# A change to a kernel

A Trainium2 kernel in raw Bass. Each change is traced through the code before it is run; then its result is given, and at the end why.

## The inputs

The reference program's inputs, by name, type and shape:

~~~text
L0_attn_x: float32 [2, 1024, 256]
L0_attn_W_kv_down: float32 [256, 64]
L0_attn_W_k_nope: float32 [64, 512]
L0_attn_W_k_rope: float32 [64, 256]
L0_attn_W_v: float32 [64, 512]
L0_attn_W_q_down: float32 [256, 192]
L0_attn_W_q_nope: float32 [192, 2048]
L0_attn_W_q_rope: float32 [192, 1024]
L0_attn_W_o: float32 [2048, 256]
L0_ffn_w1: float32 [1024, 256]
L0_ffn_b1: float32 [1024]
L0_ffn_w2: float32 [256, 1024]
L0_ffn_b2: float32 [256]
~~~

## The kernel

This version passes the check below. Parts that the changes do not touch are left out, as marked.

~~~python
from contextlib import ExitStack
import concourse.bass as bass
from concourse import mybir
P = 128
B, T, D = 2, 1024, 256
H, HKV = 16, 4
ROPE, NOPE, VD = 64, 128, 128
LAT, QR = 64, 192
INNER = 1024
LN_EPS, Q_EPS, QMAX = 1e-5, 1e-8, 127.0
SCALE = float(ROPE + NOPE) ** -0.5
MAGIC = 12582912.0
MASKED = -1e30
LOWEST = -3e38
N = B * T
NT = T // P
TT = N // P
RES = 4
OUT_AT = {4: 0, 6: 1, 8: 2, 10: 3}
DVE_QUANT = {(0, 1), (1, 1)}
FFN_ORDER = [(1, c) for c in (2, 3, 4, 5, 6, 7, 0, 1)] + [(0, c) for c in range(8)]
FFN_BANKS = (0, 2, 5)
HALVES = (1, 0)
QUARTERS = tuple(2 * h + k for h in HALVES for k in range(2))
REP = H // HKV
STEPS = B * REP
CH = 512
VC = LAT + 1
F32, F32R, F16, BF16, U32 = (mybir.dt.float32, mybir.dt.float32r, mybir.dt.float16, mybir.dt.bfloat16,
                             mybir.dt.uint32)
ALU, ACT, AX = mybir.AluOpType, mybir.ActivationFunctionType, mybir.AxisListType
def score_chunks():
    chunks = []
    for j in range(NT):
        q, left = j * P, T - j * P
        while left:
            w = left if left <= CH else (CH if left - CH >= 2 * P else left - 2 * P)
            chunks.append((j, q - P, 2 * P, P) if w == P else (j, q, w, w))
            q, left = q + w, left - w
    return chunks
KEY_BANKS = ((0, 1), (2, 5))
WVO_BANKS = (0, 1, 2, 6)
FT_BANKS = (6, 6, 6, 6, 0, 1, 2, 5)
CHUNKS = score_chunks()
NC = len(CHUNKS)
ENDS = [max(c for c, x in enumerate(CHUNKS) if x[0] == j) + 1 for j in range(NT)]
SBANKS, PFRING, PRING = 3, 4, 4
assert NC % SBANKS == 0 and NC % PFRING == 0 and NT % PRING == 0
MAX_UNITS = [[(7, 0)], [(6, 0)], [(5, 0)], [(4, 0)], [(3, 0), (2, CH)], [(1, 0), (0, CH)]]
NU = len(MAX_UNITS)
USES = NU + 1
MAX_SLOT = {0: (1, 2), 1: (1, 3), 2: (1, 4), 3: (1, 5), 5: (1, 6), 6: (2, 0), 7: (2, 1)}
assert [u for _, u in sorted((m * -NT + slot, u) for slot, (m, u) in MAX_SLOT.items())] == list(range(USES))
QHI_SLOT = 4
MISC = [
    [(2, "turn", 0), (3, "turn", 1), (5, "query", 0), (6, "query", 1)],
    [(0, "out", 0), (1, "out", 1), (2, "out", 2), (3, "out", 3), (5, "query", 0), (6, "query", 1)],
    [(2, "turn", 0), (3, "turn", 1), (5, "query", 0), (6, "query", 1)],
    [(5, "query", 0), (6, "query", 1)],
]
MISC_TURN = B * sum(len(m) for m in MISC)
MISC_BASE = 6
def misc_index(s, kind, k):
    n = sum(len(MISC[t % REP]) for t in range(s))
    return n + [x[1:] for x in MISC[s % REP]].index((kind, k))
def build(nc, x, w_kv_down, w_k_nope, w_k_rope, w_v, w_q_down, w_q_nope, w_q_rope, w_o, w1, b1, w2, b2,
          cos_rows, sin_rows, out):
    with ExitStack() as ctx:
        def sb(name, shape, dt, where=ctx):
            return where.enter_context(nc.sbuf_tensor(name, shape, dt))
        def sem(name):
            return ctx.enter_context(nc.semaphore(name))
        wq_dram = nc.dram_tensor("wq_split", [H, P, 4 * P], F32).ap()
        kr_dram = nc.dram_tensor("k_rotated", [B, HKV, ROPE, 2, T], F32).ap()
# ... lines 75 to 91 left out
        qx_t = ffn_t[:, 0:2 * N].rearrange("p (k n) -> p k n", k=2)
        w1_t = ffn_t[:, 2 * N:2 * N + 2 * INNER].rearrange("p (k n) -> p k n", k=2)
        w2_t = ffn_t[:, 2 * N + 2 * INNER:2 * N + 4 * INNER].rearrange("p (t n) -> p t n", n=D)
        wo_sb = ffn_t[:, :].bitcast(F32).rearrange("p (h n) -> p h n", n=D)
        small = sb("small", [P, 256], F32)
        sm = {}
        at = 0
        for name, w in (("mean_var", 2 * TT), ("var_eps", TT), ("rstd", TT), ("half", 4), ("rsx", 1), ("rw1s", 8), ("rw2s", 2), ("rkpow", 1), ("rsh", 1), ("tick", 1), ("xall", 1), ("sx", 1), ("w1s", 8),
                        ("w2s", 2), ("s1", 8), ("b1", 8), ("kmax", 2), ("kpow", 1), ("hmax", 16), ("hrow", 1),
                        ("hall", 1), ("sh", 1), ("mcol", 2 * NT), ("recip", 8), ("xrow", 1), ("gelu", 1), ("xmax", 4)):
            sm[name] = small[:, at:at + w]
            at += w
        assert at <= 256
        bnst = sb("bnst", [P, 4, 6], F32)
        m_cast = sb("m_cast", [NT, 2, P], BF16)
        m_row = [sb(f"m_row{i}", [2, T], BF16) for i in range(2)]
        psum = ctx.enter_context(nc.psum_tensor("psum", [P, 8 * CH], F32))
        bank = [psum[:, i * CH:(i + 1) * CH] for i in range(8)]
        score, pmax, head, misc = bank[0:3], psum[:, 3 * CH:5 * CH], bank[5:7], bank[7]
        prep = ExitStack()
        ctx.enter_context(prep)
# ... lines 113 to 133 left out
        w1_sb, w2_sb = (w[:, :, :, :].bitcast(F32).rearrange("p h k m -> p (h k m)").rearrange("p (t n) -> p t n", t=t)
                        for w, t in zip(w_split, (INNER // P, D // P)))
        w1q = wqr_a[:, :, :].rearrange("p h r -> p (h r)").bitcast(BF16).rearrange("p (t d) -> p t d", d=D)
        w2q = wqr_r[:, :, :].rearrange("p h r -> p (h r)").bitcast(BF16).rearrange("p (t d) -> p t d", d=INNER)
        xq = kv_f[:, :].bitcast(BF16).rearrange("p (t d) -> p t d", d=D)
        prep.close()
        att = ExitStack()
        ctx.enter_context(att)
        wq = [sb(f"wq{i}", [P, 4, P], F32R, att) for i in range(REP)]
        q_raw = [sb(f"q_raw{i}", [P, T], F32, att) for i in range(2)]
        q_swap = sb("q_swap", [ROPE, T], F32, att)
        q_lo = [sb(f"q_lo{i}", [P, T], F32R, att) for i in range(2)]
        junk = sb("junk", [P, T], BF16, att)
        q_hi = [sb(f"q_hi{i}", [P, T], F32R, att) for i in range(4)]
        p_full = [sb(f"p_full{i}", [P, CH], F32, att) for i in range(PFRING)]
        p_hi = [sb(f"p_hi{i}", [P, T], F16, att) for i in range(PRING)]
        p_lo = [sb(f"p_lo{i}", [P, T], F16, att) for i in range(PRING)]
        o_norm = sb("o_norm", [P, NT, 2 * LAT], F32, att)
        o_hi = [sb(f"o_hi{i}", [P, T], F32R, att) for i in range(2)]
        o_lo = [sb(f"o_lo{i}", [P, T], F32R, att) for i in range(2)]
        att.close()
        ffn = ExitStack()
        ctx.enter_context(ffn)
        hid = sb("hid", [P, 2, INNER // P, T], F32, ffn)
        s2_row = sb("s2_row", [P, 2, D], F32, ffn)
        b2_row = sb("b2_row", [P, 2, D], F32, ffn)
        dg = sb("dg", [P, 2, P], F32, ffn)
        hq = sb("hq", [P, INNER // P, CH], BF16, ffn)
        hq2 = sb("hq2", [P, INNER // P, CH], BF16, ffn)
        res = [sb(f"res{i}", [P, 2, D], F32, ffn) for i in range(RES)]
        hqs = [hq, hq2]
        names = """wd_in wk_in wkr_in wqr_in tab_in wo_in w12_in b1_in acc_in b2_in
            consts var_done rstd_done pool_half ones_set xn_done dve_step xt_psum xt_hi_done xt_lo_done wd_split
            down_psum down_hi down_lo wkr_split wt_psum wt_copied wqt_psum wqt_copied wqk_psum wqk_hi wqk_lo
            wqr_hi wqr_lo kr_psum kr_ab kr_sum kr_hi kr_lo kv_pow kvt_psum kvt_hi kvt_lo wvo_psum wvo_hi_done
            wvo_lo_done xpart_done xmax_done xall_done x_rounded xq_done w_scaled w_rounded w1q_done w2q_done ft_psum ft_copied
            prep_pe prep_act prep_dve prep_pool prep_sp fill_p fill_o
            score_done exp_done lo_done pv_done head_read max_done max_read misc_full misc_used
            rotated pool_step qhi_done qlo_done o_hi_done m_split m_cast_done m_row_in norm_step
            att_pool att_sp f_quant_dve
            f_psum f_gelu f_max f_hrow f_hall f_step f_att f_bias f_round f_quant f_out f_mul f_res f_s2 f_dg f_dgps""".split()
        S = {n: sem(n) for n in names}
# ... lines 176 to 185 left out
        NPART = 4
        PT = TT // NPART
        def q_of(m):
            return (m % STEPS) // REP, m % REP
        def hid_quarter(i):
            t = QUARTERS[i]
            return hid[:, t // 2, :, (t % 2) * CH:(t % 2 + 1) * CH]
        @block.sync
        def _(sp):
            def load_x(t):
                sp.dma_start(acc[:, t * PT:(t + 1) * PT, :], x_tok[:, t * PT:(t + 1) * PT, :]).then_inc(x_parts[t], 16)
            def load_wqn(g):
                c = slice(g * REP * NOPE, (g + 1) * REP * NOPE)
                sp.dma_start(wqn_a[g % 2][:, :], w_q_nope[0:P, c]).then_inc(wqn_in[g % 2], 16)
                sp.dma_start(wqn_r[g % 2][:, :], w_q_nope[P:QR, c]).then_inc(wqn_in[g % 2], 16)
# ... lines 201 to 215 left out
            def load_wq(r):
                sp.dma_start(wq[r][:, :, :].bitcast(F32), wq_dram[r].rearrange("p (k m) -> p k m", k=4)).then_inc(wq_in[r], 16)
# ... lines 218 to 241 left out
            def store_keys(n):
                gp, t = n // 4, n % 4
                b, cb = t // 2, slice(t % 2 * CH, (t % 2 + 1) * CH)
                sp.wait_ge(S["kr_hi"], n + 1)
                sp.wait_ge(S["kr_lo"], n + 1)
                sp.dma_start(kr_dram[b, 2 * gp:2 * gp + 2, :, :, cb].rearrange("g r k t -> (g r) k t"),
                             k_split[n % 2][:, :, :].bitcast(F32)).then_inc(kr_stored[n % 2], 16)
# ... lines 249 to 260 left out
            def row_of_maxima(n, s):
                sp.wait_ge(S["m_cast_done"], n + 1)
                for k in range(2):
                    sp.dma_start(m_row[s % 2][k:k + 1, :], m_cast[:, k, :]).then_inc(S["m_row_in"], 16)
# ... lines 265 to 268 left out
            with sp.Fori(0, HKV) as g:
                nxt = (g + 1) % HKV
                for s in range(STEPS):
# ... lines 272 to 277 left out
                    if s % REP == REP - 1:
                        b = s // REP
                        sp.wait_ge(S["score_done"], NC * STEPS * g + NC * (s + 1))
                        src = kr_dram[b].rearrange("g r k t -> g k r t")
                        for k, dst in enumerate((k_hi[b], k_lo[b])):
                            sp.dma_start(dst[0:ROPE, :].bitcast(F32), src[bass.ds(nxt, 1), k, :, :]
                                         .rearrange("g r t -> (g r) t")).then_inc(kr_in[b], 16)
            sp.wait_ge(S["m_row_in"], 32 * (HKV * STEPS + 1))
            for r in range(REP):
                sp.wait_ge(wq_in[r], 16 * (HKV + 1))
            for b in range(B):
                sp.wait_ge(kr_in[b], 32 * (HKV + 1))
            sp.sem_inc(S["att_sp"], 1)
            sp.wait_ge(S["pv_done"], NT * STEPS * HKV + PRING)
            for k in range(2):
                sp.dma_start(b2_row[:, k, :], b2.rearrange("(a n) -> a n", a=1).broadcast_to([P, D])).then_inc(S["b2_in"], 16)
# ... lines 294 to 300 left out
        def _(pool):
# ... lines 302 to 317 left out
            def weight_low(g):
                hs, ws = slice(g * REP, (g + 1) * REP), w_split[g % 2]
                pool.wait_ge(S["wqr_hi"], 2 * (g + 1))
                for k, w in enumerate((wqr_a, wqr_r)):
                    pool.tensor_tensor(ws[:, :, 2 * k + 1, 0:ROPE], w[:, hs, :], ws[:, :, 2 * k, 0:ROPE], ALU.subtract)\
                        .then_inc(S["wqr_lo"], 1)
# ... lines 324 to 333 left out
            def keys_low(n):
                pool.wait_ge(S["kr_hi"], n + 1)
                pool.tensor_tensor(k_split[n % 2][:, 1, :], kt_a[n % 2][:, :], k_split[n % 2][:, 0, :], ALU.subtract)\
                    .then_inc(S["kr_lo"], 1)
                pool.wait_ge(S["kr_lo"], n + 1)
# ... lines 339 to 342 left out
            HR = ROPE // 2
            def rotate(n, s, used):
                raw = q_raw[s % 2]
                pool.wait_ge(S["misc_used"], used)
                pool.tensor_tensor(q_swap[0:HR, :], raw[HR:ROPE, :], sin_sb[HR:ROPE, :], ALU.mult)\
                    .then_inc(S["pool_step"], 1)
# ... lines 349 to 358 left out
            def query_low(n, s):
                pool.wait_ge(S["qhi_done"], n + 1)
                pool.tensor_tensor(q_lo[s % 2][:, :], q_raw[s % 2][:, :], q_hi[s % 4][:, :], ALU.subtract)\
                    .then_inc(S["qlo_done"], 1)
                pool.wait_ge(S["qlo_done"], n + 1)
# ... lines 364 to 379 left out
            with pool.Fori(0, HKV) as g:
                for s in range(STEPS):
                    rotate(STEPS * g + s + 3, s + 3,
                           MISC_TURN * g + (MISC_BASE + misc_index(s, "query", 1) + 1))
                    pool.wait_ge(S["score_done"], NC * STEPS * g + NC * (s + 1))
                    query_low(STEPS * g + s + 2, s + 2)
            pool.wait_ge(S["qlo_done"], HKV * STEPS + 2)
            pool.sem_inc(S["att_pool"], 1)
            pool.wait_ge(S["b2_in"], 32)
# ... lines 389 to 404 left out
        def _(act):
# ... lines 406 to 412 left out
            def xt(t):
                for k in range(2):
                    act.wait_ge(S["xt_psum"], 2 * t + k + 1)
                    if t >= 2:
                        act.wait_ge(S["down_psum"], 2 * (t - 1))
                    act.activation(xt_hi[t % 2][:, k, :], bank[2 * (t % 2) + k], ACT.Copy)\
                       .then_inc(S["xt_hi_done"], 1)
            def down(t):
                b, c, cb = t // 2, slice(t * CH, (t + 1) * CH), slice(t % 2 * CH, (t % 2 + 1) * CH)
                ranks, rest = bank[2 * (t % 2)], bank[2 * (t % 2) + 1]
                act.wait_ge(S["down_psum"], 2 * t + 1)
                act.activation(qc_hi[:, c], ranks, ACT.Copy).then_inc(S["down_hi"], 1)
                act.wait_ge(S["down_psum"], 2 * t + 2)
                act.activation(qc_rest[0:LAT, c], rest[0:LAT, :], ACT.Copy).then_inc(S["down_hi"], 1)
                act.activation(k_hi[b][LAT:P, cb], rest[LAT:P, :], ACT.Copy).then_inc(S["down_hi"], 1)
                act.activation(kv_f[LAT:P, c], rest[LAT:P, :], ACT.Copy).then_inc(S["down_hi"], 1)
            def weight_turned(g):
                if g:
                    act.wait_ge(S["wqk_psum"], g)
                for k in range(2):
                    act.wait_ge(S["wqt_psum"], 2 * g + k + 1)
                    act.activation(wqn_t[:, 2 * k:2 * k + 2, :],
                                   bank[4 + k][:, 0:2 * QR].rearrange("p (h q) -> p h q", q=QR), ACT.Copy)\
                       .then_inc(S["wqt_copied"], 1)
# ... lines 437 to 463 left out
            def keys_high(n):
                act.wait_ge(S["kr_sum"], n + 1)
                act.activation(k_split[n % 2][:, 0, :], kt_a[n % 2][:, :], ACT.Copy).then_inc(S["kr_hi"], 1)
            def query(n, s, idx, k):
                act.wait_ge(S["misc_full"], idx + 1)
                if k == 0 and n is not None:
                    act.wait_ge(S["qlo_done"], n - 1)
                act.activation(q_raw[s % 2][:, k * CH:(k + 1) * CH], misc[:, :], ACT.Copy).then_inc(S["misc_used"], 1)
            def query_high(n, s):
                act.wait_ge(S["rotated"], n + 1)
                act.activation(q_hi[s % 4][:, :], q_raw[s % 2][:, :], ACT.Copy).then_inc(S["qhi_done"], 1)
            def both_chunks(m):
                for k in range(2):
                    query(m if m == 2 else None, m, 2 * m + k, k)
            def turned_integers(i):
                act.wait_ge(S["ft_psum"], i + 1)
                src = bank[FT_BANKS[i]].bitcast(BF16)
                if i < 4:
                    dst = qx_t[:, i // 2, (i % 2) * T:(i % 2 + 1) * T]
                elif i < 6:
                    dst = w1_t[:, i - 4, :]
                else:
                    dst, src = w2_t[:, 4 * (i - 6):4 * (i - 5), :], src.rearrange("p (t n) -> p t n", n=D)
                act.activation(dst, src, ACT.Copy).then_inc(S["ft_copied"], 1)
            def weight_integers(k, w, q, name, tiles):
                act.wait_ge(S["w_scaled"], 1)
                for t in range(tiles):
                    ins = act.activation(w[:, t, :], w[:, t, :], ACT.Copy, scale=sm["rw1s" if k == 0 else "rw2s"][:, t:t + 1],
                                         bias=MAGIC)
                ins.then_inc(S["w_rounded"], 1)
                act.wait_ge(S["wqr_lo"], 2 * HKV)
                act.wait_ge(S["w_rounded"], k + 1)
                act.activation(q, w, ACT.Copy, bias=-MAGIC).then_inc(S[name], 1)
# ... lines 497 to 505 left out
            for k in range(4):
                act.wait_ge(S["wvo_psum"], k + 1)
                act.activation(wvo_hi[:, 2 + 2 * k:4 + 2 * k, :], bank[WVO_BANKS[k]].rearrange("p (h n) -> p h n", n=D),
                               ACT.Copy, scale=sm["kpow"]).then_inc(S["wvo_hi_done"], 1)
            weight_integers(0, w1_sb, w1q, "w1q_done", INNER // P)
            act.wait_ge(S["x_rounded"], 1)
            act.activation(xq, acc[:, :, :], ACT.Copy, bias=-MAGIC).then_inc(S["xq_done"], 1)
# ... lines 513 to 520 left out
            act.wait_ge(S["ft_copied"], 8)
            act.sem_inc(S["prep_act"], 1)
            act.sem_inc(S["exp_done"], SBANKS)
            for s in ("prep_pe", "prep_dve", "prep_pool", "prep_sp"):
                act.wait_ge(S[s], 1)
            def turn_high(pair, k, idx):
                act.wait_ge(S["misc_full"], idx + 1)
                act.activation(o_hi[pair][:, k * CH:(k + 1) * CH], misc[:, :], ACT.Copy).then_inc(S["o_hi_done"], 1)
            with act.Fori(0, HKV) as g:
                for s in range(STEPS):
                    n = STEPS * g + s
                    for j in range(NT):
                        for c in range(ENDS[j - 1] if j else 0, ENDS[j]):
                            _, q0, w, used = CHUNKS[c]
                            src = score[c % SBANKS][:, w - used:w]
                            o = q0 + w - used - j * P
                            act.wait_ge(S["score_done"], NC * n + (c + 1))
                            if c == (ENDS[j - 1] if j else 0):
                                act.wait_ge(S["pv_done"], NT * n + (j + 1))
                            act.activation(p_hi[j % PRING][:, o:o + used], src, ACT.Exp, scale=SCALE)
                            act.wait_ge(S["lo_done"], NC * n + (c + 1))
                            act.activation(p_full[c % PFRING][:, 0:used], src, ACT.Exp, scale=SCALE)\
                               .then_inc(S["exp_done"], 1)
                        for slot, kind, k in MISC[s % REP]:
                            if slot != j:
                                continue
                            idx = MISC_TURN * g + (MISC_BASE + misc_index(s, kind, k))
                            if kind == "query":
                                query(n + 3, s + 3, idx, k)
                            elif kind == "turn":
                                turn_high(1 if s % REP == 0 else 0, k, idx)
                        if j == QHI_SLOT:
                            query_high(n + 2, s + 2)
            act.activation(sm["gelu"], sm["half"][:, 0:1], ACT.Gelu)
            act.wait_ge(S["b1_in"], 16)
            for i in range(16):
# ... lines 557 to 562 left out
                act.activation(hid[:, half, c, :], psum[:, first:first + 2 * CH], ACT.Gelu,
                               scale=sm["s1"][:, c:c + 1], bias=sm["b1"][:, c:c + 1]).then_inc(S["f_gelu"], 1)
                if i < 2:
                    turn_high(1, i, MISC_TURN * HKV + MISC_BASE + i)
            for t in range(4):
                for hf in range(2):
                    if (t, hf) in DVE_QUANT:
                        continue
                    act.wait_ge(S["f_round"], 2 * t + hf + 1)
                    if t >= 2 and hf == 0:
                        act.wait_ge(S["f_out"], 2 * (t - 1))
                    cs = slice(4 * hf, 4 * hf + 4)
# ... lines 575 to 577 left out
        def _(dve):
            step = [0]
            def chained(ins):
                step[0] += 1
                ins.then_inc(S["dve_step"], 1)
                dve.wait_ge(S["dve_step"], step[0])
            mv = sm["mean_var"].rearrange("p (t k) -> p t k", k=2)
            def statistics(t):
                dve.wait_ge(x_parts[t], 16)
                for i in range(PT):
                    ins = dve.bn_stats(bnst[:, i, :], acc[:, PT * t + i, :])
                chained(ins)
                for i in range(PT):
                    ins = dve.bn_aggr(mv[:, PT * t + i, :], bnst[:, i, :])
                chained(ins)
                dve.tensor_scalar(sm["var_eps"][:, PT * t:PT * t + PT], mv[:, PT * t:PT * t + PT, 1], LN_EPS, None,
                                  ALU.add).then_inc(S["var_done"], 1)
            def layernorm(t):
                dve.wait_ge(S["rstd_done"], t + 1)
                for i in range(PT):
                    k = PT * t + i
                    ins = dve.tensor_scalar(acc[:, k, :], acc[:, k, :], mv[:, k, 0:1], sm["rstd"][:, k:k + 1],
                                            ALU.subtract, ALU.mult)
                ins.then_inc(S["xn_done"], 1)
            def swapped_key_weights():
                dve.wait_ge(S["wkr_in"], 16)
                halves = wkr[LAT:P, 0:2, :].rearrange("p k (g a r) -> p k g a r", g=HKV, a=2)
                for a in range(2):
                    ins = dve.tensor_scalar(halves[:, 1, :, a, :], halves[:, 0, :, 1 - a, :], -1.0, None, ALU.mult)
                    if a == 0:
                        chained(ins)
                ins.then_inc(S["wkr_split"], 1)
            def xt_low(t):
                for k in range(2):
                    dve.wait_ge(S["xt_hi_done"], 2 * t + k + 1)
                    dve.tensor_tensor(xt_lo[t % 2][:, k, :], bank[2 * (t % 2) + k], xt_hi[t % 2][:, k, :], ALU.subtract)\
                       .then_inc(S["xt_lo_done"], 1)
            def down_low(t):
                b, c, cb = t // 2, slice(t * CH, (t + 1) * CH), slice(t % 2 * CH, (t % 2 + 1) * CH)
                ranks, rest = bank[2 * (t % 2)], bank[2 * (t % 2) + 1]
                dve.wait_ge(S["down_hi"], 4 * t + 1)
                dve.tensor_tensor(qc_lo[:, c], ranks, qc_hi[:, c], ALU.subtract).then_inc(S["down_lo"], 1)
                dve.wait_ge(S["down_hi"], 4 * t + 4)
                dve.tensor_tensor(qc_rest[LAT:P, c], rest[0:LAT, :], qc_rest[0:LAT, c], ALU.subtract)\
                   .then_inc(S["down_lo"], 1)
                dve.tensor_tensor(k_lo[b][LAT:P, cb], rest[LAT:P, :], k_hi[b][LAT:P, cb], ALU.subtract)\
                   .then_inc(S["down_lo"], 1)
            def weight_low(g):
                ws = w_split[g % 2]
                dve.wait_ge(S["wqk_hi"], 3 * (g + 1))
                pk = bank[6].rearrange("p (k h l) -> p k h l", k=2, l=LAT)
                dve.tensor_tensor(ws[:, :, 1, ROPE:P], pk[:, 0], ws[:, :, 0, ROPE:P], ALU.subtract)\
                   .then_inc(S["wqk_lo"], 1)
                for o in (0, LAT):
                    dve.tensor_tensor(ws[o:o + LAT, :, 3, ROPE:P], pk[0:LAT, 1], ws[o:o + LAT, :, 2, ROPE:P],
                                      ALU.subtract).then_inc(S["wqk_lo"], 1)
# ... lines 634 to 638 left out
            def largest(t):
                dve.wait_ge(S["xn_done"], t + 1)
                dve.tensor_reduce(sm["xmax"][:, t:t + 1], acc[:, PT * t:PT * t + PT, :].rearrange("p t d -> p (t d)"),
                                  AX.X, ALU.max, apply_absolute_value=True).then_inc(S["xpart_done"], 1)
# ... lines 643 to 669 left out
            def keys_products(n):
                cb = slice(n % 2 * CH, (n % 2 + 1) * CH)
                dve.wait_ge(S["kr_psum"], n + 1)
                if n >= 2:
                    dve.wait_ge(S["kr_lo"], n - 1)
                dve.tensor_tensor(kt_a[n % 2][:, :], bank[KEY_BANKS[n % 2][0]], cos_sb[:, cb], ALU.mult).then_inc(S["kr_ab"], 1)
                if n >= 1:
                    dve.wait_ge(S["kr_sum"], n)
                dve.tensor_tensor(kt_b[:, :], bank[KEY_BANKS[n % 2][1]], sin_sb[:, cb], ALU.mult).then_inc(S["kr_ab"], 1)
            def latent_powers():
                chained(dve.tensor_reduce(sm["kmax"][LAT:P, 0:1], kv_f[LAT:P, :], AX.X, ALU.max, apply_absolute_value=True))
                chained(dve.tensor_scalar(sm["kmax"][LAT:P, 1:2], sm["kmax"][LAT:P, 0:1], 1e-30, None, ALU.max))
                chained(dve.tensor_single_scalar(sm["kpow"][LAT:P, :].bitcast(U32), sm["kmax"][LAT:P, 1:2].bitcast(U32),
                                                 0x7F800000, ALU.bitwise_and))
                chained(dve.tensor_copy(sm["kpow"][0:LAT, :], sm["kpow"][LAT:P, :]))
                chained(dve.reciprocal(sm["rkpow"][LAT:P, :], sm["kpow"][LAT:P, :]))
                dve.tensor_scalar(kv_f[LAT:P, :], kv_f[LAT:P, :], sm["rkpow"][LAT:P, :], None, ALU.mult)\
                   .then_inc(S["kv_pow"], 1)
            mcol = sm["mcol"].rearrange("p (k i) -> p k i", k=2)
            def maxima(n, s, u):
                dve.wait_ge(S["max_done"], USES * n + (u + 1))
                dve.memset(sm["tick"], 0.0)
                for i, o in MAX_UNITS[u]:
                    w = (i + 1) * P
                    ins = dve.tensor_tensor_reduce(junk[:, o:o + w], pmax[:, o:o + w], cmask[:, T - w:T], 1.0, LOWEST,
                                                   ALU.add, ALU.max, mcol[:, s % 2, i:i + 1])
                ins.then_inc(S["max_read"], 1)
            def cast_maxima(n):
                dve.wait_ge(S["max_done"], USES * n + USES)
                dve.wait_ge(S["m_row_in"], 32 * n)
                dve.tensor_scalar(m_cast[:, 0, :], pmax[0:NT, 0:P], -1.0, None, ALU.mult).then_inc(S["m_split"], 1)
                dve.wait_ge(S["m_split"], n + 1)
                dve.scalar_tensor_tensor(out=m_cast[:, 1, :], in0=pmax[0:NT, 0:P], scalar=-1.0, in1=m_cast[:, 0, :],
                                         op0=ALU.mult, op1=ALU.subtract).then_inc(S["m_cast_done"], 1)
                dve.wait_ge(S["m_cast_done"], n + 1)
                dve.sem_inc(S["max_read"], 1)
            def pmax_use(n, s, u):
                if u < NU:
                    maxima(n, s, u)
                else:
                    cast_maxima(n)
            def normalise(n2, pv, half, odd, turned):
                hb = head[half][:, 0:4 * VC].rearrange("p (t c) -> p t c", c=VC)
                rc = sm["recip"][:, 4 * half:4 * half + 4]
                dve.wait_ge(S["pv_done"], pv)
                dve.reciprocal(rc, hb[:, :, LAT]).then_inc(S["norm_step"], 1)
                dve.wait_ge(S["norm_step"], n2)
                if turned is not None:
                    dve.wait_ge(S["misc_full"], turned)
                dve.tensor_tensor(o_norm[:, 4 * half:4 * half + 4, LAT * odd:LAT * odd + LAT], hb[:, :, 0:LAT],
                                  rc.unsqueeze(2).broadcast_to([P, 4, LAT]), ALU.mult).then_inc(S["head_read"], 1)
            def turn_low(pair, k, nth):
                dve.wait_ge(S["o_hi_done"], nth)
                c = slice(k * CH, (k + 1) * CH)
                dve.tensor_tensor(o_lo[pair][:, c], misc[:, :], o_hi[pair][:, c], ALU.subtract).then_inc(S["misc_used"], 1)
            def add_out(b, k, idx):
                dve.wait_ge(S["misc_full"], idx + 1)
                dve.wait_ge(S["acc_in"], 16)
                a = acc[:, NT * b + 2 * k:NT * b + 2 * k + 2, :]
                dve.tensor_tensor(a, misc[:, :].rearrange("p (t n) -> p t n", n=D), a, ALU.add).then_inc(S["misc_used"], 1)
            dve.wait_ge(S["tab_in"], 32)
# ... lines 731 to 733 left out
            HR = ROPE // 2
# ... lines 735 to 752 left out
            chained(ins)
            dve.sem_inc(S["w_scaled"], 1)
            for k in range(4):
                dve.wait_ge(S["wvo_hi_done"], k + 1)
# ... lines 757 to 761 left out
            chained(dve.tensor_scalar(sm["sx"], sm["xall"], 1.0 / QMAX, Q_EPS, ALU.mult, ALU.max))
            dve.tensor_scalar(sm["s1"], sm["w1s"], sm["sx"], None, ALU.mult)
            chained(dve.reciprocal(sm["rsx"], sm["sx"]))
            xf = acc[:, :, :].rearrange("p t d -> p (t d)")
# ... lines 766 to 773 left out
                    dve.wait_ge(S["kr_sum"], n + 1)
                    dve.tensor_copy(k_split[n % 2][:, 0, :], kt_a[n % 2][:, :]).then_inc(S["kr_hi"], 1)
                pmax_use(0, 0, n - 2)
                if n > 6:
                    m = n - 1
                    dve.wait_ge(S["kr_hi"], m + 1)
                    dve.tensor_tensor(k_split[m % 2][:, 1, :], kt_a[m % 2][:, :], k_split[m % 2][:, 0, :], ALU.subtract)\
                       .then_inc(S["kr_lo"], 1)
            for k in range(2):
                pmax_use(1, 1, k)
            dve.sem_inc(S["prep_dve"], 1)
            dve.sem_inc(S["head_read"], 1)
            dve.sem_inc(S["lo_done"], PFRING)
            for s in ("prep_pe", "prep_act", "prep_pool", "prep_sp"):
                dve.wait_ge(S[s], 1)
            for i in (2, 3):
                dve.memset(p_hi[i][:, 0:2 * P], 1.0).then_inc(S["fill_p"], 1)
                dve.memset(p_lo[i][:, 0:2 * P], 0.0).then_inc(S["fill_p"], 1)
            dve.wait_ge(S["fill_o"], 3)
            with dve.Fori(0, HKV) as g:
                for s in range(STEPS):
                    n = STEPS * g + s
                    r = s % REP
                    base = MISC_TURN * g + MISC_BASE
                    for j in range(NT):
                        for c in range(ENDS[j - 1] if j else 0, ENDS[j]):
                            if c == (ENDS[j - 1] if j else 0) and j in MAX_SLOT:
                                m, u = MAX_SLOT[j]
                                pmax_use(n + m, s + m, u)
                            if j == 1 and c == ENDS[j] - 1:
                                normalise(2 * n + 1, NT * n + PRING, 1, (s + 1) % 2, None)
                            _, q0, w, used = CHUNKS[c]
                            o = q0 + w - used - j * P
                            dve.wait_ge(S["exp_done"], NC * n + (c + 1 + SBANKS))
                            if c == (ENDS[j - 1] if j else 0):
                                dve.wait_ge(S["pv_done"], NT * n + (j + 1))
                            dve.tensor_tensor(p_lo[j % PRING][:, o:o + used], p_full[c % PFRING][:, 0:used],
                                              p_hi[j % PRING][:, o:o + used], ALU.subtract).then_inc(S["lo_done"], 1)
                        for slot, kind, k in MISC[r]:
                            idx = base + misc_index(s, kind, k)
                            if kind == "turn" and j == slot:
                                turn_low(1 if r == 0 else 0, k, 8 * g + (4 * (s // 4) + 2 * (r // 2) + k + 1))
                            if kind == "out" and j == slot:
                                add_out(1 - s // REP, k, idx)
                        if j == 6:
                            turned = base + misc_index(s, "turn", 1) + 1 if r % 2 == 0 else None
                            normalise(2 * n + 2, NT * n + PRING + 4, 0, s % 2, turned)
            end = STEPS * HKV
            base = MISC_TURN * HKV + MISC_BASE
            normalise(2 * end + 1, NT * end + PRING, 1, 1, None)
            dve.wait_ge(S["pv_done"], NT * end + PRING)
            for k in range(2):
                dve.tensor_scalar(dg[:, k, :], identf[:, :], sm["w2s"][:, k:k + 1], None, ALU.mult).then_inc(S["f_dg"], 1)
            for i in range(16):
                dve.wait_ge(S["f_gelu"], i + 1)
# ... lines 829 to 832 left out
                if i in OUT_AT:
                    k = OUT_AT[i]
                    dve.wait_ge(S["f_att"], k + 1)
                    a = acc[:, NT + 2 * k:NT + 2 * k + 2, :]
                    dve.tensor_tensor(a, bank[(4, 7)[k % 2]].rearrange("p (t n) -> p t n", n=D), a, ALU.add)\
                       .then_inc(S["f_step"], 1)
# ... lines 839 to 846 left out
            def result(u):
                dve.wait_ge(S["f_out"], u + 1)
                if u >= RES:
                    dve.wait_ge(stored[u % RES], 16 * (u // RES))
                dve.tensor_tensor(res[u % RES][:, :, :], bank[u % 4].rearrange("p (t n) -> p t n", n=D), s2_row[:, :, :],
                                  ALU.mult).then_inc(S["f_mul"], 1)
            for t in range(4):
                for hf in range(2):
                    h = hid_quarter(t)[:, 4 * hf:4 * hf + 4, :]
                    dve.tensor_scalar(h, h, sm["rsh"], MAGIC, ALU.mult, ALU.add).then_inc(S["f_round"], 1)
                    if (t, hf) in DVE_QUANT:
                        dve.wait_ge(S["f_round"], 2 * t + hf + 1)
                        dve.tensor_scalar(hqs[t % 2][:, 4 * hf:4 * hf + 4, :], h, -MAGIC, None, ALU.add)\
                           .then_inc(S["f_quant_dve"], 1)
                if t == 0:
                    dve.wait_ge(S["f_dgps"], 1)
                    for k in range(2):
                        dve.tensor_scalar(s2_row[:, k, :], bank[7][:, 0:D], sm["sh"], None, ALU.mult).then_inc(S["f_s2"], 1)
                    dve.wait_ge(S["f_s2"], 2)
                if t == 2:
# ... lines 867 to 871 left out
        def _(pe):
            def mm(dst, lhs, rhs, start, stop, last=None):
                ins = pe.matmul(dst, lhs, rhs, start=start, stop=stop, skip_group_check=True)
                if last is not None:
                    ins.then_inc(last, 1)
                return ins
            def split3(dst, lhs, rhs, last):
                n = len(lhs)
                for k in range(n):
                    (lh, ll), (rh, rl) = lhs[k], rhs[k]
                    mm(dst, lh, rh, k == 0, False)
                    mm(dst, lh, rl, False, False)
                    ins = mm(dst, ll, rh, False, k == n - 1)
                if last is not None:
                    ins.then_inc(last, 1)
            def turn_xn(t):
                pe.wait_ge(S["xn_done"], t + 1)
                if t >= 2:
                    pe.wait_ge(S["down_hi"], 4 * (t - 1))
                    pe.wait_ge(S["down_lo"], 3 * (t - 1))
                for k in range(2):
                    for i in range(PT):
                        ins = pe.transpose(bank[2 * (t % 2) + k][:, i * P:(i + 1) * P],
                                           acc[:, PT * t + i, k * P:(k + 1) * P], identf[:, :])
                    ins.then_inc(S["xt_psum"], 1)
            def down(t):
                pe.wait_ge(S["xt_lo_done"], 2 * t + 2)
                for m in range(2):
                    ms = slice(m * P, (m + 1) * P)
                    split3(bank[2 * (t % 2) + m], [(wd_hi[:, k, ms], wd_lo[:, k, ms]) for k in range(2)],
                           [(xt_hi[t % 2][:, k, :], xt_lo[t % 2][:, k, :]) for k in range(2)], S["down_psum"])
            def turn_weights(g):
                pe.wait_ge(wqn_in[g % 2], 32 * (g // 2 + 1))
                if g:
                    pe.wait_ge(S["wqt_copied"], 2 * g)
                for k in range(2):
                    o = bank[4 + k]
                    for hh in range(2):
                        cols = slice((2 * k + hh) * NOPE, (2 * k + hh + 1) * NOPE)
                        pe.transpose(o[:, hh * QR:hh * QR + P], wqn_a[g % 2][:, cols], identf[:, :])
                        ins = pe.transpose(o[:, hh * QR + P:(hh + 1) * QR], wqn_r[g % 2][:, cols],
                                           identf[0:QR - P, 0:QR - P])
                    ins.then_inc(S["wqt_psum"], 1)
            def join_weights(g):
                pe.wait_ge(S["wt_copied"], 1)
                pe.wait_ge(S["wqt_copied"], 2 * g + 2)
                if g:
                    pe.wait_ge(S["wqk_lo"], 3 * g)
                o = bank[6]
                for hh in range(REP):
                    mm(o[:, hh * LAT:(hh + 1) * LAT], wqn_t[:, hh, 0:P], wkv_t[:, g, :], True, True)
                    ins = mm(o[0:LAT, (REP + hh) * LAT:(REP + hh + 1) * LAT], wqn_t[:, hh, P:QR], wkv_t[:, g, :], True, True)
                ins.then_inc(S["wqk_psum"], 1)
# ... lines 925 to 942 left out
            def keys(n):
                gp, t = n // 4, n % 4
                b, cb = t // 2, slice(t % 2 * CH, (t % 2 + 1) * CH)
                if n < 2:
                    pe.wait_ge(S["down_lo"], 3 * (NPART - 1 + n))
                    pe.wait_ge(S["down_hi"], 4 * (NPART - 1 + n))
                else:
                    pe.wait_ge(S["kr_ab"], 2 * (n - 2) + 2)
                for k in range(2):
                    ms = slice(gp * P, (gp + 1) * P)
                    split3(bank[KEY_BANKS[n % 2][k]], [(wkr_hi[LAT:P, k, ms], wkr_lo[LAT:P, k, ms])],
                           [(k_hi[b][LAT:P, cb], k_lo[b][LAT:P, cb])], S["kr_psum"] if k else None)
            def query(b, r, k, idx):
                pe.wait_ge(S["misc_used"], idx)
                w = wq[r]
                c = slice(b * T + k * CH, b * T + (k + 1) * CH)
                mm(misc[:, :], w[:, 0, :], qc_hi[:, c], True, False)
                mm(misc[:, :], w[:, 0, :], qc_lo[:, c], False, False)
                mm(misc[:, :], w[:, 1, :], qc_hi[:, c], False, False)
                mm(misc[:, :], w[:, 2, :], qc_rest[:, c], False, False)
                mm(misc[:, :], w[:, 3, :], qc_rest[:, c], False, True, S["misc_full"])
            def first_queries(m):
                pe.wait_ge(wq_in[m], 16)
                for k in range(2):
                    query(0, m, k, 2 * m + k)
            def max_unit(n, s, u):
                b = (s % STEPS) // REP
                pe.wait_ge(S["max_read"], USES * n + u)
                for i, o in MAX_UNITS[u]:
                    w = max((i + 1) * P, 2 * P)
                    for c in range(0, w, CH):
                        cw = min(CH, w - c)
                        if w - c > CH and w - c - CH < 2 * P:
                            cw = CH
                        ins = mm(pmax[:, o + c:o + c + cw], q_hi[s % 4][:, i * P:(i + 1) * P], k_hi[b][:, c:c + cw],
                                 True, True)
                ins.then_inc(S["max_done"], 1)
            def pmax_use(n, s, u):
                if u < NU:
                    max_unit(n, s, u)
                else:
                    pe.wait_ge(S["max_read"], USES * n + NU)
                    pe.transpose(pmax[0:NT, 0:P], sm["mcol"][:, NT * (s % 2):NT * (s % 2 + 1)], identf[:, :])\
                      .then_inc(S["max_done"], 1)
            def scores(n, s, j):
                b = s // REP
                ks = slice(j * P, (j + 1) * P)
                for c in range(ENDS[j - 1] if j else 0, ENDS[j]):
                    _, q0, w, used = CHUNKS[c]
                    qs = slice(q0, q0 + w)
                    o = score[c % SBANKS][:, 0:w]
                    pe.wait_ge(S["exp_done"], NC * n + (c + 1))
                    qh, ql = q_hi[s % 4], q_lo[s % 2]
                    mm(o, k_hi[b][:, ks], qh[:, qs], True, False)
                    mm(o, k_lo[b][:, ks], qh[:, qs], False, False)
                    mm(o, k_hi[b][:, ks], ql[:, qs], False, False)
                    if q0 + w - used == j * P:
                        mm(o[:, w - used:w - used + P], cmask[:, T - P:T], ident[:, :], False, False)
                    mm(o, ones_b[0:2, 0:P], m_row[s % 2][:, qs], False, True, S["score_done"])
            def values(s, j, lo, read=None):
                b = (s % STEPS) // REP
                pe.wait_ge(S["lo_done"], lo)
                v = kv_tok[:, NT * b + j, :]
                for i in range(j, NT):
                    if read is not None and i % 4 == 0:
                        pe.wait_ge(S["head_read"], read[i // 4])
                    o = head[i // 4][:, (i % 4) * VC:(i % 4 + 1) * VC]
                    qs = slice((i - j) * P, (i - j + 1) * P)
                    mm(o, p_hi[j % PRING][:, qs], v[:, 0:VC], j == 0 and i % 4 == 0, False)
                    mm(o[:, 0:LAT], p_hi[j % PRING][:, qs], v[:, VC:VC + LAT], False, False)
                    ins = mm(o, p_lo[j % PRING][:, qs], v[:, 0:VC], False, True)
                ins.then_inc(S["pv_done"], 1)
            def turn_pair(k, idx, read):
                pe.wait_ge(S["head_read"], read)
                pe.wait_ge(S["misc_used"], idx)
                for i in range(4):
                    ins = pe.transpose(misc[:, i * P:(i + 1) * P], o_norm[:, 4 * k + i, :], identf[:, :])
                ins.then_inc(S["misc_full"], 1)
            def out_product(o, k, entry):
                for i in range(2):
                    ts_ = slice((2 * k + i) * P, (2 * k + i + 1) * P)
                    oi = o[:, i * D:(i + 1) * D]
                    for p in range(2):
                        hi = wvo_hi[:, bass.ds(entry + p, 1), :].rearrange("p a n -> p (a n)")
                        lo = wvo_lo[:, bass.ds(entry + p, 1), :].rearrange("p a n -> p (a n)")
                        mm(oi, o_hi[p][:, ts_], hi, p == 0, False)
                        mm(oi, o_hi[p][:, ts_], lo, False, False)
                        ins = mm(oi, o_lo[p][:, ts_], hi, False, p == 1)
                return ins
            def out_tiles(k, entry, idx):
                pe.wait_ge(S["misc_used"], idx)
                out_product(misc, k, entry).then_inc(S["misc_full"], 1)
# ... lines 1035 to 1056 left out
            def turn_integers(i, tiles):
                if 0 < i < 4:
                    pe.wait_ge(S["ft_copied"], i)
                o = bank[FT_BANKS[i]].bitcast(BF16)
                for k, tile in enumerate(tiles):
                    ins = pe.transpose(o[:, k * P:(k + 1) * P], tile, ident[:, :])
                ins.then_inc(S["ft_psum"], 1)
            def turn_xq(k):
                turn_integers(k, [xq[:, (k % 2) * 8 + i, (k // 2) * P:(k // 2 + 1) * P] for i in range(8)])
# ... lines 1066 to 1084 left out
            for k in range(2):
                turn_integers(6 + k, [w2q[:, i % 2, 4 * k + i // 2::INNER // P] for i in range(8)])
            pe.wait_ge(S["qhi_done"], 2)
            for u in range(2):
# ... lines 1089 to 1096 left out
            pe.wait_ge(S["fill_p"], 4)
            pe.sem_inc(S["pv_done"], PRING - 2)
            with pe.Fori(0, HKV) as g:
                for s in range(STEPS):
                    n = STEPS * g + s
                    base = MISC_TURN * g + MISC_BASE
                    pe.wait_ge(S["qlo_done"], n + 1)
                    pe.wait_ge(S["m_row_in"], 32 * n + 32)
                    for j in range(NT):
                        scores(n, s, j)
                        if j in MAX_SLOT:
                            m, u = MAX_SLOT[j]
                            if u == 0:
                                pe.wait_ge(S["qhi_done"], n + m + 1)
                                if (s + m) % REP == 0:
                                    b = (s + m) % STEPS // REP
                                    pe.wait_ge(kr_in[b], 32 * g + (32 if b else 64))
                            pmax_use(n + m, s + m, u)
                        if j < 2:
                            values(s - 1 + STEPS, NT - 2 + j, NC * n + PFRING - (NC - ENDS[NT - 2 + j])
                                   if j == 0 else NC * n + PFRING)
                        else:
                            values(s, j - 2, NC * n + (PFRING + ENDS[j - 2]), (2 * n + 1, 2 * n + 2) if j == 2 else None)
                        for slot, kind, k in MISC[s % REP]:
                            if slot != j:
                                continue
                            idx = base + misc_index(s, kind, k)
                            if kind == "query":
                                m = s + 3
                                b, r = q_of(m)
                                if k == 0:
                                    pe.wait_ge(wq_in[r], 16 * g + (16 if m < STEPS else 32))
                                query(b, r, k, idx)
                            elif kind == "turn":
                                turn_pair(k, idx, 2 * n + 2)
                            else:
                                out_tiles(k, 2 * g + 2 * (s // REP), idx)
            end = HKV * STEPS
            base = MISC_TURN * HKV + MISC_BASE
            values(STEPS - 1, NT - 2, NC * end + PFRING - 1)
            values(STEPS - 1, NT - 1, NC * end + PFRING)
            pe.wait_ge(S["exp_done"], NC * end + SBANKS)
            pe.wait_ge(S["max_read"], USES * (end + 1) + 2)
            for i in range(16):
                half, c = FFN_ORDER[i]
                if i >= 3:
                    pe.wait_ge(S["f_gelu"], i - 2)
                for h in range(2):
                    for k in range(2):
                        mm(bank[FFN_BANKS[i % 3] + h], w1_t[:, k, c * P:(c + 1) * P],
                           qx_t[:, k, half * T + h * CH:half * T + (h + 1) * CH], k == 0, k == 1,
                           S["f_psum"] if h and k else None)
                if i < 2:
                    turn_pair(i, base + i, 2 * end + 2)
                if i in OUT_AT:
                    k = OUT_AT[i]
# ... lines 1153 to 1163 left out
            for u in range(TT // 2):
# ... lines 1165 to 1170 left out
                for i in range(2):
                    tok = slice(((2 * u + i) % 4) * P, ((2 * u + i) % 4 + 1) * P)
                    for c in range(8):
                        mm(bank[u % 4][:, i * D:(i + 1) * D], hqs[t % 2][:, c, tok], w2_t[:, c, :], c == 0, c == 7,
                           S["f_out"] if (i == 1 and c == 7) else None)
_INS = ["L0_attn_x", "L0_attn_W_kv_down", "L0_attn_W_k_nope", "L0_attn_W_k_rope", "L0_attn_W_v", "L0_attn_W_q_down",
        "L0_attn_W_q_nope", "L0_attn_W_q_rope", "L0_attn_W_o", "L0_ffn_w1", "L0_ffn_b1", "L0_ffn_w2", "L0_ffn_b2"]
def rotation_tables():
    import numpy as np
    theta = (np.float32(1.0) / np.power(np.float32(10000.0), np.arange(0, ROPE, 2, dtype=np.float32) / np.float32(ROPE))
             ).astype(np.float32)
    ang = np.outer(theta, np.arange(T, dtype=np.float32)).astype(np.float32)
    cos, sin = np.cos(ang.astype(np.float64)), np.sin(ang.astype(np.float64))
    return (np.concatenate([cos] * 4).astype(np.float32),
            np.concatenate([sin, -sin] * 2).astype(np.float32))
def kernel(**inputs):
# ... lines 1187 to 1191 left out
    for name in _INS:
        a = np.ascontiguousarray(inputs[name])
        arrays[f"in_{name}"] = a
        args.append(nc.dram_tensor(f"in_{name}", a.shape, mybir.dt.from_np(a.dtype), kind="ExternalInput").ap())
    for name, a in zip(("cos", "sin"), rotation_tables()):
        arrays[f"in_{name}"] = a
        args.append(nc.dram_tensor(f"in_{name}", a.shape, F32, kind="ExternalInput").ap())
    out = nc.dram_tensor("out_x", (B, T, D), F32, kind="ExternalOutput").ap()
# ... lines 1200 to 1203 left out
~~~

## The check

Each version is built for the chip and then run in the instruction-level simulator with its race detector on. The run must end, and the outputs must be finite and agree with the reference within bounds. A version can fail by a data race, a semaphore race, a deadlock, NaN or inf, wrong values, a read of memory that it has not written, or a refusal by the build. The simulator fills memory that was never written with NaN and refuses most reads of bytes that still belong to an earlier tile.

## Change 1, to the kernel above

~~~diff
--- before.py
+++ after.py
@@ -44,8 +44,9 @@
 CHUNKS = score_chunks()
 NC = len(CHUNKS)
 ENDS = [max(c for c, x in enumerate(CHUNKS) if x[0] == j) + 1 for j in range(NT)]
-SBANKS, PFRING, PRING = 3, 4, 4
-assert NC % SBANKS == 0 and NC % PFRING == 0 and NT % PRING == 0
+SBANKS, PRING = 3, 4
+LO_BASE = SBANKS
+assert NC % SBANKS == 0 and NT % PRING == 0
 MAX_UNITS = [[(7, 0)], [(6, 0)], [(5, 0)], [(4, 0)], [(3, 0), (2, CH)], [(1, 0), (0, CH)]]
 NU = len(MAX_UNITS)
 USES = NU + 1
@@ -145,7 +146,6 @@
         q_lo = [sb(f"q_lo{i}", [P, T], F32R, att) for i in range(2)]
         junk = sb("junk", [P, T], BF16, att)
         q_hi = [sb(f"q_hi{i}", [P, T], F32R, att) for i in range(4)]
-        p_full = [sb(f"p_full{i}", [P, CH], F32, att) for i in range(PFRING)]
         p_hi = [sb(f"p_hi{i}", [P, T], F16, att) for i in range(PRING)]
         p_lo = [sb(f"p_lo{i}", [P, T], F16, att) for i in range(PRING)]
         o_norm = sb("o_norm", [P, NT, 2 * LAT], F32, att)
@@ -538,9 +538,7 @@
                             if c == (ENDS[j - 1] if j else 0):
                                 act.wait_ge(S["pv_done"], NT * n + (j + 1))
                             act.activation(p_hi[j % PRING][:, o:o + used], src, ACT.Exp, scale=SCALE)
-                            act.wait_ge(S["lo_done"], NC * n + (c + 1))
-                            act.activation(p_full[c % PFRING][:, 0:used], src, ACT.Exp, scale=SCALE)\
-                               .then_inc(S["exp_done"], 1)
+                            act.activation(src, src, ACT.Exp, scale=SCALE).then_inc(S["exp_done"], 1)
                         for slot, kind, k in MISC[s % REP]:
                             if slot != j:
                                 continue
@@ -783,7 +781,7 @@
                 pmax_use(1, 1, k)
             dve.sem_inc(S["prep_dve"], 1)
             dve.sem_inc(S["head_read"], 1)
-            dve.sem_inc(S["lo_done"], PFRING)
+            dve.sem_inc(S["lo_done"], LO_BASE)
             for s in ("prep_pe", "prep_act", "prep_pool", "prep_sp"):
                 dve.wait_ge(S[s], 1)
             for i in (2, 3):
@@ -807,7 +805,7 @@
                             dve.wait_ge(S["exp_done"], NC * n + (c + 1 + SBANKS))
                             if c == (ENDS[j - 1] if j else 0):
                                 dve.wait_ge(S["pv_done"], NT * n + (j + 1))
-                            dve.tensor_tensor(p_lo[j % PRING][:, o:o + used], p_full[c % PFRING][:, 0:used],
+                            dve.tensor_tensor(p_lo[j % PRING][:, o:o + used], score[c % SBANKS][:, w - used:w],
                                               p_hi[j % PRING][:, o:o + used], ALU.subtract).then_inc(S["lo_done"], 1)
                         for slot, kind, k in MISC[r]:
                             idx = base + misc_index(s, kind, k)
@@ -991,7 +989,7 @@
                     _, q0, w, used = CHUNKS[c]
                     qs = slice(q0, q0 + w)
                     o = score[c % SBANKS][:, 0:w]
-                    pe.wait_ge(S["exp_done"], NC * n + (c + 1))
+                    pe.wait_ge(S["lo_done"], NC * n + (c + 1))
                     qh, ql = q_hi[s % 4], q_lo[s % 2]
                     mm(o, k_hi[b][:, ks], qh[:, qs], True, False)
                     mm(o, k_lo[b][:, ks], qh[:, qs], False, False)
@@ -1113,10 +1111,10 @@
                                     pe.wait_ge(kr_in[b], 32 * g + (32 if b else 64))
                             pmax_use(n + m, s + m, u)
                         if j < 2:
-                            values(s - 1 + STEPS, NT - 2 + j, NC * n + PFRING - (NC - ENDS[NT - 2 + j])
-                                   if j == 0 else NC * n + PFRING)
+                            values(s - 1 + STEPS, NT - 2 + j, NC * n + LO_BASE - (NC - ENDS[NT - 2 + j])
+                                   if j == 0 else NC * n + LO_BASE)
                         else:
-                            values(s, j - 2, NC * n + (PFRING + ENDS[j - 2]), (2 * n + 1, 2 * n + 2) if j == 2 else None)
+                            values(s, j - 2, NC * n + (LO_BASE + ENDS[j - 2]), (2 * n + 1, 2 * n + 2) if j == 2 else None)
                         for slot, kind, k in MISC[s % REP]:
                             if slot != j:
                                 continue
@@ -1133,9 +1131,9 @@
                                 out_tiles(k, 2 * g + 2 * (s // REP), idx)
             end = HKV * STEPS
             base = MISC_TURN * HKV + MISC_BASE
-            values(STEPS - 1, NT - 2, NC * end + PFRING - 1)
-            values(STEPS - 1, NT - 1, NC * end + PFRING)
-            pe.wait_ge(S["exp_done"], NC * end + SBANKS)
+            values(STEPS - 1, NT - 2, NC * end + LO_BASE - 1)
+            values(STEPS - 1, NT - 1, NC * end + LO_BASE)
+            pe.wait_ge(S["lo_done"], NC * end + LO_BASE)
             pe.wait_ge(S["max_read"], USES * (end + 1) + 2)
             for i in range(16):
                 half, c = FFN_ORDER[i]
~~~

### Trace

1. Hunks in order.
   - Constants: `PFRING` goes and `LO_BASE = SBANKS` = 3 comes in. The `NC % PFRING` assert goes.
   - Allocation: the four `p_full` tensors leave the `att` stack, 4 × 512 × 4 B = 8 KiB per partition. Every later `att` tensor may move.
   - ACT: `wait_ge(lo_done)` and the write of `p_full` go. `activation(src, src, Exp)` now writes score banks 0–2 in place and raises `exp_done`.
   - DVE prologue: `lo_done` starts at 3, not 4.
   - DVE loop: the subtract reads `score[c % SBANKS][:, w - used:w]`.
   - PE `scores`: waits on `lo_done` instead of `exp_done`.
   - PE `values` calls and the epilogue: the base becomes `LO_BASE`, and the last wait becomes `lo_done`.

2. Do the counts fit? `score_chunks` gives two chunks each for j = 0..3 and one each for j = 4..7. So NC = 12 and ENDS = 2,4,6,8,9,10,11,12. Global chunk G uses bank G % 3, and its last user is G-3. After DVE finishes G-3, `lo_done` is 3 + (G-3) + 1 = G+1, which is the value PE waits for. First trip: G = 0 waits for 1 and the base is 3. Middle: n = 5, c = 4, G = 64 waits for 65, the value left by chunk 61. Last: G = 383 waits for 384, left by chunk 380. `values` at j = 0 waits for 12n+2, which chunk 12n-2 (the previous j = 6) leaves. At j = 2 it waits for 12n+5, left by chunk 1. All counts are exact.

3. Is the first score write ordered after the prologue readers of banks 0–2? DVE raises `lo_done` before it waits for `prep_act`, so that semaphore alone is too early. However, `pe.wait_ge(S["fill_p"], 4)` stands before the loop. The DVE memsets that raise it follow DVE's wait for `prep_act`, itself raised after `act.wait_ge(S["ft_copied"], 8)`. That line orders the ACT readers.

4. Are the in-place operands legal? ScalarE writes fp32 to PSUM, a 4-byte dtype, which is allowed. The DVE subtract has one PSUM input (`score`) and one SBUF input (`p_hi`), within the limit of one PSUM tensor input. The `p_hi` activation reads `src` before the next activation overwrites it. The hazard is a read followed by a later write on one stream, with no wait between the two. The next `mm(..., True, False)` has start set, so values left by ACT are overwritten.

5. Can engines collide on a score bank? ACT works on G after `score_done`, DVE after that chunk's `exp_done`, and PE returns only after `lo_done`. PE's order after ACT is carried through DVE's `exp_done` wait. Neighbouring chunks lie in different banks, so no pair overlaps.

6. Does the tighter ring deadlock? PE `scores(1)` needs chunks -1 and 0; `scores(2)` needs 1 and 2; `scores(3)` needs 3 and 4; slots 4–7 need 5, 6, 7, 8. Each belongs to an earlier slot. DVE's chunk 3 sits behind `normalise` with pv = 8n+4, which PE reaches with slot 1's `values` (2 + 8n + 2). That comes before `scores(2)`, so it resolves. DVE at j = 6 needs pv 8n+8, reached in slot 5. `pmax_use` on DVE in slot j needs PE's unit of slot j, and `scores(j)` needs only earlier DVE slots. No cycle appears.

7. The removed allocation remains. What lies over the tensors that moved? `att.close()` is followed by `ffn` from the same starting point, so the two stacks overlay. Offsets in KiB from that point, before the change: `wq` 0–8, `q_raw` 8–16, `q_swap` 16–20, `q_lo` 20–28, `junk` 28–30, `q_hi` 30–46, `p_full` 46–54, `p_hi` 54–62, `p_lo` 62–70, `o_norm` 70–74, `o_hi` 74–82, `o_lo` 82–90. After it: `p_hi` 46–54, `p_lo` 54–62, `o_norm` 62–66, `o_hi[0]` 66–70, `o_hi[1]` 70–74, `o_lo` 74–82.

8. The `ffn` stack does not move: `hid` 0–64, `s2_row` 64–66, `b2_row` 66–68, `dg` 68–69, `hq` 69–77, `hq2` 77–85, `res` 85–93. Before the change `b2_row` lay on `p_lo[2]` and `dg` on `p_lo[3]`. The waits `sp.wait_ge(S["pv_done"], NT * STEPS * HKV + PRING)` and DVE's matching one protect exactly those last reads. Now `b2_row` covers `o_hi[0]` tokens 0–511 and `dg` covers tokens 512–767.

9. Is `o_hi[0]` still live then? The last pair 0 is turned at s = 6 of the last trip. In the FFN part ACT calls only `turn_high(1, i, ...)`, which refills pair 1. `out_product` loops `for p in range(2)` and reads `o_hi[p][:, ts_]`, so pair 0 of the last group is still needed. PE does that for batch 1 at i = 4, 6, 8, 10 (`OUT_AT`). The call is partly left out, but DVE's `f_att` wait and its add into `acc[:, NT + 2 * k:...]` show those products are formed there.

10. What orders the `b2_row` DMA against them? SP waits for `pv_done` = 8·32 + 4 = 260. PE brings it there with `values(STEPS - 1, NT - 1, ...)`, before the i loop starts. Printed readers of `b2_in` include Pool's `wait_ge(S["b2_in"], 32)`, and nothing printed holds SP back until `f_att`. DMA write and PE read of 66–68 are thus unordered. The same holds for DVE: after `pv_done` it writes `dg[:, k, :]` at once, before it waits for any `f_gelu` or `f_att`, while PE reads those bytes at k = 2 (i = 8).

11. Do other overlays move too? `hid` half 1, c = 7 (60–64) meets `o_norm` 62–64. It is written by ACT at i = 5, after `f_psum` 6, which follows `turn_pair(1)` on PE. That one is ordered.

12. Forecast. The score ring, counts and operands hold. The fault is the 8 KiB shift: `b2_row` and `dg` are written over live `o_hi[0]` with only `pv_done` as guard. Wrong values would follow as well, but the race detector should meet the unordered accesses first, as a data race in SBUF.

Verdict before the run: it fails with a data race (chance of passing: 4 in 100).

### Result

The version failed with a data race.

~~~text
RaceCondition: Single-core race (core 0)
READ(o_hi0) without proper synchronization with prior op WRITE(b2_row) that updates b2_in to 16, but this READ only waited on b2_in >= 0. The prior op is SDMA packets on HWDGE queue of SP (qSPDynamicHW) engines 0,1,2,3,4,5,6,7,8,9,10,11,12,13,14,15 (#140 on engine 0).
Prior Instruction I-279 :  SP DMACopy wait:S[pv_done]>=260 out=[dt.float32@b2_row_set:[[512, 128], [1, 256]]] in=[dt.float32@in_L0_ffn_b2_set:[[0, 128], [1, 256]]] queue=qSPDynamicHW mode=Copy oob_is_err=True cce_op=AluOpType.bypass single_packet=False ant_dge_precooked=True  update:S[b2_in]+=16
Current Instruction I-6317 :  PE Matmult wait:S[misc_used]>=136 out=[dt.float32@psum_set+2048:[[4096, 128], [1, 256]]] in=[dt.float32r@wvo_hi_set+2048:[[2560, 128], [1, 256]], dt.float32r@o_hi0_set:[[1024, 128], [1, 128]]] start_tensor_calc=True stop_tensor_calc=False tile_size=(128, 128) tile_position=(0, 0) 
~~~

## Trying a fix

Step 10 found this. I-279 is its `b2_row` DMA, held only by `pv_done` >= 260; I-6317 is PE's `o_hi0` read for tokens 0–127, with `b2_in` >= 0. The same shift exposes `dg`. Both tensors need bytes outside every live `att` tensor.

~~~diff
--- before.py
+++ after.py
@@ -156,9 +156,9 @@
         ctx.enter_context(ffn)
         hid = sb("hid", [P, 2, INNER // P, T], F32, ffn)
+        hq = sb("hq", [P, INNER // P, CH], BF16, ffn)
+        hq2 = sb("hq2", [P, INNER // P, CH], BF16, ffn)
         s2_row = sb("s2_row", [P, 2, D], F32, ffn)
         b2_row = sb("b2_row", [P, 2, D], F32, ffn)
         dg = sb("dg", [P, 2, P], F32, ffn)
-        hq = sb("hq", [P, INNER // P, CH], BF16, ffn)
-        hq2 = sb("hq2", [P, INNER // P, CH], BF16, ffn)
         res = [sb(f"res{i}", [P, 2, D], F32, ffn) for i in range(RES)]
         hqs = [hq, hq2]
~~~

`b2_row` moves to 82–84 KiB and `dg` to 84–85, past `o_lo`, which ends at 82. `hq` (64–72), `hq2` (72–80) and `s2_row` (80–82) cover `o_norm`, `o_hi` and `o_lo`, but are written after DVE's last `f_att` wait, directly or through `f_round`. The total stays 93 KiB and `res` does not move. The remaining risk is an overlay with left-out `prep` tensors or an access in a left-out line; that appears small. Chance of passing: 88 in 100.

The patched version passed the check.

The pass bears out that moving `b2_row` and `dg` past `att` closes the race in the simulator; the patched version was not run on a chip. It cures the fault and gives up no printed overlap and no part of the change. The `ffn` total stays 93 KiB. The forecast's reliance on `f_att` is likely right, but its increments stand in left-out lines. The `dg` move was not tested alone. Other bytes were one remedy and not the only one: a wait ahead of each write that covers the last read of `o_hi[0]` beneath it would also do, if placed where it blocks nothing that those reads need.

## Why change 1 failed

The deciding rule comes from the code and the message: a write to overlaid bytes must be ordered after the old tenant's last read and last write. Before the change those bytes held `p_lo`, whose last reads `pv_done` does cover. A chip could be harmed too, since a DMA landing before PE's reads puts bias values into the output product.

The trace in hindsight. The forecast was right. Steps 7 to 10 decided it: the two layouts in KiB, the live `o_hi[0]`, and `pv_done` = 260 as the guard that comes too early. One sentence of step 10 is likely false: "The same holds for DVE". The last two increments of `misc_used`, to 136, likely come from DVE's final `turn_low` calls, which stand in left-out lines. Those likely follow the `dg` writes in DVE's stream, since none is printed between the trip loop and the FFN loop, part of which is left out. The matmul's wait for 136 then puts the `dg` writes before PE's output products. By this reading they overwrite live data in a fixed order and are not unordered with those reads.

The result settles the partly hidden call in step 9, since the output product does read `o_hi0` at this point. The second fault, `dg` at 68–69 over tokens 512–767 of `o_hi[0]`, is absent from the patched version. By that order it alone should show as a refused read and not as a race, but no version with it alone was run. The passing run, with the ring of three score banks unchanged, agrees with steps 2 to 6 in the simulator.

To carry over. When a buffer is removed from one of two overlaid allocation stacks, recompute both layouts. For each write of the later stack, check that it is ordered after the last read and the last write of whichever tensor now lies beneath it.
